# A change to a kernel

A Trainium2 kernel in raw Bass. Each change is traced through the code before it is run; then its result is given, and at the end why.

## The inputs

From the reference program:

~~~python
kernel_name = 'mk_decoder_postln_d2_seqx_r8_1e1409'
~~~

The reference program's inputs, by name, type and shape:

~~~text
x: float32 [32, 64, 256]
ctx_2048: float32 [32, 64, 256]
L0_attn_wq: float32 [2048, 256]
L0_attn_wk: float32 [512, 256]
L0_attn_wv: float32 [512, 256]
L0_attn_wo: float32 [256, 2048]
L0_xattn_w_in: float32 [192, 64]
L0_xattn_b_in: float32 [192]
L0_xattn_w_out: float32 [64, 64]
L0_xattn_b_out: float32 [64]
L0_xattn_w_ct: float32 [64, 64]
L0_xattn_b_ct: float32 [64]
L0_ffn_gate_w: float32 [256, 8]
L0_ffn_up_w: float32 [256, 1024]
L0_ffn_down_w: float32 [1024, 256]
L0_ffn_expert_weight: float32 [256, 256]
L0_ffn_ln_gamma: float32 [256]
L0_ffn_ln_beta: float32 [256]
L1_attn_w_qkv: float32 [256, 8192]
L1_attn_w_z: float32 [256, 4096]
L1_attn_w_b: float32 [256, 32]
L1_attn_w_a: float32 [256, 32]
L1_attn_conv_w: float32 [8192, 4]
L1_attn_dt_bias: float32 [32]
L1_attn_a_log: float32 [32]
L1_attn_norm_w: float32 [128]
L1_attn_w_out: float32 [4096, 256]
L1_xattn_gamma: float32 []
L1_ffn_gate_w: float32 [64, 256]
L1_ffn_w_gate: float32 [64, 96, 256]
L1_ffn_w_up: float32 [64, 96, 256]
L1_ffn_w_down: float32 [64, 256, 96]
~~~

## The kernel

This version passes the check below. Parts that the changes do not touch are left out, as marked.

~~~python
from contextlib import ExitStack
import concourse.bass as bass
import numpy as np
from concourse import mybir
F32 = mybir.dt.float32
BF16 = mybir.dt.bfloat16
ALU = mybir.AluOpType
ACT = mybir.ActivationFunctionType
AX = mybir.AxisListType
P = 128
D = 256
DC = D // P
SEQ = 64
NSEQ = 32
ROWS = SEQ * NSEQ
TILES = ROWS // P
LN_EPS = 1e-5
START = 1
class Mem:
    def __init__(self, nc, ctx, stage):
        self.nc, self.ctx, self.stage, self.used = nc, ctx, stage, []
        ctx.callback(self.clear)
    def clear(self):
        if self.used:
            self.nc.clear_and_free_semaphores(self.used)
            self.nc.all_engine_barrier()
    def sb(self, name, shape, dt=F32):
        return self.ctx.enter_context(self.nc.sbuf_tensor(f"{self.stage}_{name}", shape, dt))
    def ps(self, name, shape=(P, 512), dt=F32):
        return self.ctx.enter_context(self.nc.psum_tensor(f"{self.stage}_{name}", list(shape), dt))
    def sem(self, name, start=START):
        self.used.append(self.nc.alloc_semaphore(f"{self.stage}_{name}"))
        if start:
            self.nc.gpsimd.sem_inc(self.used[-1], start)
        return self.used[-1]
    def sems(self, name, n, start=START):
        return [self.sem(f"{name}{i}", start) for i in range(n)]
class NormSems:
    def __init__(self, m, u):
        self.r, self.st, self.mv, self.var, self.rstd, self.out = (
            m.sem(f"{name}{u}") for name in
            ("ln_r_ready", "ln_stats_ready", "ln_mean_ready", "ln_var_ready", "ln_rstd_ready", "ln_out_ready"))
def norm_stats(dve, s, r, st, mv, waiter, turn, n):
    for j in range(n):
        dve.wait_ge(s.r, START + turn * n + j + 1)
        dve.bn_stats(st[j], r[j]).then_inc(s.st, 1)
    for j in range(n):
        dve.wait_ge(s.st, START + turn * n + j + 1)
        dve.memset(waiter[:, j:j + 1], 0.0)
        dve.bn_aggr(mv[j], st[j]).then_inc(s.mv, 1)
def norm_rstd(pool, s, mv, var, eps, power, rstd, turn, n):
    for j in range(n):
        pool.wait_ge(s.mv, START + turn * n + j + 1)
        pool.tensor_tensor(var[j], mv[j][:, 1:2], eps, ALU.add).then_inc(s.var, 1)
    for j in range(n):
        pool.wait_ge(s.var, START + turn * n + j + 1)
        pool.tensor_tensor(rstd[j], var[j], power, ALU.pow).then_inc(s.rstd, 1)
def norm_apply(dve, s, out, r, mv, rstd, turn, n, done=None):
    for j in range(n):
        dve.wait_ge(s.rstd, START + turn * n + j + 1)
        dve.tensor_scalar(out[j], r[j], mv[j][:, 0:1], rstd[j], ALU.subtract, ALU.mult)\
           .then_inc(done or s.out, 1)
def stage_lightning(nc, src, dst, A):
    H, HKV, DH = 16, 4, P
    G = H // HKV
    TS = 2
    N = TS * P
    SLOTS = 2
    TURNS = ROWS // (N * SLOTS)
    QK = H + HKV
    GROUPS = QK // 2
    V0 = 1 + GROUPS
    S0 = V0 + TS
    O0 = S0 + TS * HKV // 2
    Y0 = O0 + TS * HKV
    FILLS = Y0 + 1
    LAG = 10
    with ExitStack() as ctx:
# ... lines 79 to 86 left out
        U = range(SLOTS)
# ... lines 88 to 266 left out
def stage_columns(nc, src, dst, ctxt, A, banded):
    H, DH = 8, 8
    T = D
    QB = T // P
    KB = T // P
    SLOTS = 2
    TURNS = TILES // SLOTS
    PER_SLOT = 2 * H
    UNITS = SLOTS * PER_SLOT
    PARTS = 3
    F16 = mybir.dt.float16
    CHUNKS = 4
    PER_CHUNK = PER_SLOT // CHUNKS
    AHEAD = 3
# ... lines 281 to 295 left out
    with ExitStack() as ctx:
        m = Mem(nc, ctx, "cb" if banded else "cf")
        U = range(SLOTS)
# ... lines 299 to 324 left out
        top = [m.sb(f"top{k_}", [P, QB]) for k_ in range(AHEAD)]
        prob = [m.sb(f"prob{k_}", [P, QB, T]) for k_ in range(AHEAD)]
# ... lines 327 to 336 left out
        mv = [m.sb(f"mv{u}", [P, 2]) for u in U]
        var = [m.sb(f"var{u}", [P, 1]) for u in U]
        rstd = [m.sb(f"rstd{u}", [P, 1]) for u in U]
        score = [m.ps(f"score{k_}") for k_ in range(AHEAD)]
        probT = [m.ps(f"probT{k_}") for k_ in range(2)]
        out = [m.ps(f"out{k_}") for k_ in range(2)]
        misc = m.ps("misc")
# ... lines 344 to 352 left out
        prob_ready = m.sem("prob_ready")
# ... lines 354 to 362 left out
        def unit(n):
            return n // PER_SLOT, n % PER_SLOT, n // H, n % H
        nc.all_engine_barrier()
        with nc.Block() as block:
# ... lines 367 to 383 left out
            def _(pe):
# ... lines 385 to 387 left out
                with pe.Fori(0, TURNS) as turn:
                    for what, n in events:
# ... lines 390 to 411 left out
                        elif what == "S":
                            u, j, _, _ = unit(n)
                            if j % PER_CHUNK == 0:
                                pe.wait_ge(qm_ready[u], START + turn * CHUNKS + j // PER_CHUNK + 1)
                            if banded and j == 0:
                                pe.wait_ge(k_ready[u], START + turn + 1)
                            pe.wait_ge(prob_ready, START + turn * UNITS + max(n - AHEAD + 1, 0))
                            b = score[n % AHEAD]
                            if banded:
                                pe.matmul(b[:, :], ident16[:, :], band16[:, :], start=True, stop=False, skip_group_check=True)
                            for i in range(QB):
# ... lines 423 to 426 left out
                        elif what == "T":
                            pe.wait_ge(prob_ready, START + turn * UNITS + n + 1)
                            pe.wait_ge(lo_ready, START + turn * UNITS + max(n - 1, 0))
                            for b in range(KB):
                                for i in range(QB):
# ... lines 432 to 434 left out
                        elif what == "V":
# ... lines 436 to 438 left out
                            if h == 0:
                                pe.wait_ge(osum_ready, START + turn * 4 + max(s - 1, 0))
                            pe.wait_ge(lo_ready, START + turn * UNITS + n + 1)
                            for i in range(QB):
# ... lines 443 to 459 left out
                        elif what == "O2" and banded:
                            pe.wait_ge(oT_ready[n], START + turn + 1)
                            pe.matmul(misc[:, T:2 * T], w["xa_wo"][:, :], oT[n][:, :], start=True, stop=True).then_inc(wo_filled[n], 1)
                        elif what == "O3" and banded:
                            pe.wait_ge(gated_ready[n], START + turn + 1)
                            pe.matmul(misc[:, 0:T], w["xa_wct"][:, :], gated[n][:, :], start=True, stop=True).then_inc(ct_filled[n], 1)
            @block.scalar
            def _(act):
                act.wait_ge(weights_in, START + 16 * len(loads))
                with act.Fori(0, TURNS) as turn:
                    for what, n in events:
# ... lines 471 to 474 left out
                        elif what == "E":
                            _, _, s, h = unit(n)
                            act.wait_ge(top_ready, START + turn * UNITS + n + 1)
                            act.wait_ge(probT_filled, START + turn * UNITS + max(n - AHEAD + 1, 0))
                            for i in range(QB):
                                last = act.activation(prob[n % AHEAD][:, i, :], score[n % AHEAD][:, i * T:i * T + T], ACT.Exp,
                                                      bias=top[n % AHEAD][:, i:i + 1], accum_out=den[s][:, h, i:i + 1])
                            last.then_inc(prob_ready, 1)
                        elif what == "T":
                            act.wait_ge(probT_filled, START + turn * UNITS + n + 1)
                            act.wait_ge(out_filled, START + turn * UNITS + max(n - AHEAD + 1, 0))
                            act.copy(hi[n % AHEAD][:, :, :].rearrange("p b t -> p (b t)"), probT[n % 2][:, :]).then_inc(hi_ready, 1)
                        elif what == "O1" and banded:
                            act.wait_ge(oT_filled[n], START + turn + 1)
# ... lines 489 to 493 left out
            def _(dve):
                dve.wait_ge(weights_in, START + 16 * len(loads))
                with dve.Fori(0, TURNS) as turn:
                    for what, n in events:
                        if what == "PV":
                            dve.wait_ge(v_filled[n], START + turn + 1)
                            flat = vf[n][:, :, :].rearrange("p b e -> p (b e)")
                            if banded:
                                dve.tensor_tensor(vf[n][:, :, :], misc[:, 0:T].rearrange("p (b e) -> p b e", b=KB),
                                                  bv[:, :].unsqueeze(1).broadcast_to([P, KB, P]), ALU.add).then_inc(v_ready[n], 1)
                            else:
                                dve.tensor_copy(flat, misc[:, 0:T]).then_inc(v_ready[n], 1)
                        elif what == "S":
                            dve.wait_ge(score_filled, START + turn * UNITS + n + 1)
                            dve.wait_ge(prob_ready, START + turn * UNITS + max(n - AHEAD + 1, 0))
                            dve.tensor_reduce(top[n % AHEAD][:, :], score[n % AHEAD][:, :].rearrange("p (i t) -> p i t", i=QB),
                                              AX.X, ALU.max, negate=True).then_inc(top_ready, 1)
                        elif what == "T":
                            dve.wait_ge(hi_ready, START + turn * UNITS + n + 1)
                            dve.tensor_tensor(lo[n % AHEAD][:, :, :].rearrange("p b t -> p (b t)"), probT[n % 2][:, :],
                                              hi[n % AHEAD][:, :, :].rearrange("p b t -> p (b t)"), ALU.subtract).then_inc(lo_ready, 1)
                        elif what == "N":
                            dve.wait_ge(out_filled, START + turn * UNITS + n * H + H)
                            dve.tensor_reduce(osum[n][:, :, :, :].rearrange("p i h d -> p (i h) d"),
                                              out[n % 2][:, 0:QB * H * PARTS * DH].rearrange("p (k c d) -> p k d c", c=PARTS, d=DH),
                                              AX.X, ALU.add).then_inc(osum_ready, 1)
                            dve.wait_ge(prob_ready, START + turn * UNITS + n * H + H)
                            dve.reciprocal(rden[n][:, :, :], den[n][:, :, :]).then_inc(rden_ready, 1)
                            dve.wait_ge(osum_ready, START + turn * 4 + n + 1)
# ... lines 523 to 576 left out
def stage_mlp(nc, src, dst, A):
    I, E = 1024, 8
    IC = I // P
    TS = 4
    N = TS * P
    SLOTS = 2
    TURNS = ROWS // (N * SLOTS)
    M0 = DC
    U0 = M0 + TS
    Y0 = U0 + IC
    FILLS = Y0 + TS
    LAG = 9
    steps = [(k, u) for s in range(FILLS + LAG) for u, k in ((0, s), (1, s - LAG)) if 0 <= k < FILLS]
    with ExitStack() as ctx:
        m = Mem(nc, ctx, "mlp")
        U = range(SLOTS)
# ... lines 593 to 603 left out
        top = [m.sb(f"top{u}", [P, TS, 8]) for u in U]
# ... lines 605 to 630 left out
        def bank_free(eng, k, u, turn):
            k -= 4
            if k < 0:
                return
            if k < M0:
                eng.wait_ge(xT_ready[u], START + turn * DC + k + 1)
            elif k < U0:
                eng.wait_ge(moe_ready[u], START + turn * TS + k - M0 + 1)
            elif k < Y0:
                eng.wait_ge(rl_ready[u], START + turn * IC + k - U0 + 1)
# ... lines 641 to 770 left out
def stage_moe(nc, src, dst, table, ys, A):
    E, K, FF, CAP = 64, 8, 96, 512
    QB = CAP // P
    PLACES = E * CAP
    NOWHERE = 1 << 20
    TS = 4
    N = TS * P
    BLOCKS = ROWS // N
# ... lines 779 to 781 left out
    with ExitStack() as outer:
# ... lines 783 to 787 left out
        AHEAD = 2
# ... lines 789 to 791 left out
        with ExitStack() as ctx:
# ... lines 793 to 800 left out
            before = m.sb("before", [P, TS + 1, E])
# ... lines 802 to 813 left out
            STEPS = 22 + 4 * TS
# ... lines 815 to 818 left out
                def _(sp):
                    for t, name in ((ident, "ident"), (triangle, "triangle"), (base, "queue_base"), (rowid, "row_id")):
                        sp.dma_start(t[:, :], A[name]).then_inc(weights_in, 16)
                    sp.dma_start(gate[:, :, :], A["moe_gateT"].rearrange("(c p) e -> p c e", p=P)).then_inc(weights_in, 16)
                    with sp.Fori(0, BLOCKS) as turn:
                        sp.wait_ge(done, START + turn)
                        sp.dma_start(xt[:, :, :], src[bass.ds(turn * N, N), :].rearrange("(t p) d -> p t d", p=P)).then_inc(x_in, 16)
# ... lines 826 to 847 left out
                def _(act):
                    with act.Fori(0, BLOCKS) as turn:
                        act.wait_ge(xT_filled, START + turn + 1)
                        act.wait_ge(logits_filled, START + turn)
                        for c in range(DC):
                            last = act.copy(xTt[:, c, :], pt[c][:, :])
                        last.then_inc(xT_ready, 1)
                        act.wait_ge(step, START + turn * STEPS + 2)
                        act.activation(expd[:, :, :], shifted[:, :, :], ACT.Exp).then_inc(exp_ready, 1)
# ... lines 857 to 862 left out
                        def chained(ins):
                            ins.then_inc(step, 1)
                            count[0] += 1
                            dve.wait_ge(step, START + turn * STEPS + count[0])
                        def wide(a):
                            return a[:, :].unsqueeze(2).broadcast_to([P, TS, E])
                        def flat(a):
                            return a[:, :, :].rearrange("p t e -> p (t e)")
# ... lines 871 to 956 left out
        with ExitStack() as ctx:
            m = Mem(nc, ctx, "exp")
            GROUP = 4
            TURNS = E // GROUP
            G = range(GROUP)
# ... lines 962 to 984 left out
                    def load(turn, e):
                        k = bass.ds(turn * GROUP + e, 1)
                        sp.dma_start(wg[e][:, :, :], A["moe_wgT"][k].rearrange("k (c p) f -> p (k c) f", p=P)).then_inc(w_in[e], 16)
                        sp.dma_start(wu[e][:, :, :], A["moe_wuT"][k].rearrange("k (c p) f -> p (k c) f", p=P)).then_inc(w_in[e], 16)
                        sp.dma_start(wd[e][:, :], A["moe_wdT"][k].rearrange("k f d -> (k f) d")).then_inc(w_in[e], 16)
                    def store(turn, e):
                        sp.wait_ge(y_ready[e], START + turn + 1)
                        sp.sem_inc(w_free, 1)
                        sp.dma_start(outputs[:, bass.ds((turn * GROUP + e) * QB, QB), :], y[e][:, :, :]).then_inc(stored[e], 16)
# ... lines 994 to 1050 left out
                    def rows_of(turn, e):
                        dve.tensor_scalar(cur[e][:, :], row_at[:, bass.ds((turn * GROUP + e) * QB, QB)], 1.0, None, ALU.mult).then_inc(cur_ready[e], 1)
# ... lines 1053 to 1077 left out
                def _(pool):
                    pool.wait_ge(clear, START + 1)
                    with pool.Fori(0, TURNS) as turn:
                        for e in G:
                            pool.wait_ge(cur_ready[e], START + turn + 1)
                            pool.wait_ge(x_filled[e], START + turn)
                            pool.sem_inc(bearer, 1)
                            for b in range(QB):
                                pool.indirect_dma_start(xg[e][:, b, :], None, src, bass.IndirectOffsetOnAxis(ap=cur[e][:, b:b + 1], axis=0),
                                                        bounds_check=ROWS - 1, oob_is_err=False).then_inc(g_in[e], 16)
        with ExitStack() as ctx:
            m = Mem(nc, ctx, "sum")
            SLOTS = AHEAD
            TURNS = TILES // SLOTS
            S = range(SLOTS)
# ... lines 1093 to 1107 left out
                def _(sp):
                    with sp.Fori(0, TURNS) as turn:
                        for u in S:
                            sp.wait_ge(stored[u], START + turn * 16)
                            sp.dma_start(x[u][:, :], src[bass.ds((turn * SLOTS + u) * P, P), :]).then_inc(x_in[u], 16)
                        for u in S:
                            sp.wait_ge(ln[u].out, START + turn + 1)
                            sp.dma_start(dst[bass.ds((turn * SLOTS + u) * P, P), :], out[u][:, :]).then_inc(stored[u], 16)
                    for u in S:
                        sp.wait_ge(stored[u], START + TURNS * 16)
                @block.vector
                def _(dve):
                    def addresses(turn, u):
                        dve.tensor_scalar(cur[u][:, :], where[:, bass.ds(turn * SLOTS + u, 1), :].rearrange("p t k -> p (t k)"), 1.0, None, ALU.mult)\
                           .then_inc(cur_ready[u], 1)
# ... lines 1123 to 1144 left out
                def _(pool):
                    with pool.Fori(0, TURNS) as turn:
                        for u in S:
                            pool.wait_ge(cur_ready[u], START + turn + 1)
                            pool.wait_ge(ln[u].r, START + turn)
                            pool.sem_inc(bearer, 1)
                            for k in range(K):
                                pool.indirect_dma_start(yg[u][:, k, :], None, ys, bass.IndirectOffsetOnAxis(ap=cur[u][:, k:k + 1], axis=0),
                                                        bounds_check=PLACES - 1, oob_is_err=False).then_inc(g_in[u], 16)
                        for u in S:
                            norm_rstd(pool, ln[u], [mv[:, u, :]], [var[:, u:u + 1]], eps[:, :], power[:, :], [rstd[:, u:u + 1]], turn, 1)
def stage_delta(nc, src, dst, scan, A):
    NK, NV, DH, KS = 16, 32, P, 4
    REP = NV // NK
    TS = 4
    N = TS * P
    UNITS = ROWS // N
    S = N // SEQ
    PAIRS = REP * TS
    LEVELS = 6
    FEATS = 2 + 2 * REP
    NORM_EPS = 1e-6
    with ExitStack() as outer:
# ... lines 1168 to 1176 left out
        with ExitStack() as ctx:
# ... lines 1178 to 1196 left out
            with nc.Block() as block:
# ... lines 1198 to 1232 left out
                def _(act):
# ... lines 1234 to 1241 left out
                    act.activation(eb[:, :, :], ab[:, :, 0:NV], ACT.Exp, scale=-1.0).then_inc(eb_ready, 1)
                    act.activation(rate[:, :], alog[:, :], ACT.Exp).then_inc(rate_ready, 1)
                    act.wait_ge(step, START + 3)
                    act.activation(ey[:, :, :], yabs[:, :, :], ACT.Exp, scale=-1.0).then_inc(ey_ready, 1)
                    act.wait_ge(ey_ready, START + 1)
                    act.wait_ge(consts, START + 1)
# ... lines 1248 to 1264 left out
                    def chained(ins):
                        ins.then_inc(step, 1)
                        count[0] += 1
                        dve.wait_ge(step, START + count[0])
# ... lines 1269 to 1284 left out
                def _(pool):
                    pool.memset(power[:, :], -0.5)
                    pool.memset(root[:, :], 0.5)
                    pool.memset(minus1[:, :], -1.0)
                    pool.memset(per_dim[:, :], float(DH) ** -2)
                    pool.memset(shrink[:, :], float(DH) ** -0.5)
                    pool.memset(eps[:, :], LN_EPS)
                    pool.memset(eps6[:, :], NORM_EPS)
                    pool.memset(ones[:, :], 1.0).then_inc(consts, 1)
        with ExitStack() as ctx:
            m = Mem(nc, ctx, "head")
            J = range(2)
# ... lines 1297 to 1301 left out
            after = m.sb("after", [P, SEQ])
# ... lines 1303 to 1308 left out
            kq = m.sb("kq", [P, 2, N])
            kq2, o2 = m.sb("kq2", [P, 2, N]), m.sb("o2", [P, REP, N])
            vu = m.sb("vu", [P, REP, N])
            zs = [m.sb(f"zs{j}", [P, TS, REP, DH]) for j in J]
            sums = [m.sb(f"sums{j}", [P, 2, TS]) for j in J]
            knrm, qnrm, kinv, qinv, qroot, klen = (m.sb(n, [P, TS]) for n in ("knrm", "qnrm", "kinv", "qinv", "qroot", "klen"))
            qfac = [m.sb(f"qfac{j}", [P, TS]) for j in range(UNITS)]
            qscale = [m.sb(f"qscale{j}", [P, TS]) for j in range(UNITS)]
            cc = m.sb("cc", [P, REP, TS])
            F, Fs = (m.sb(n, [P, REP, TS, SEQ]) for n in ("F", "Fs"))
            mT = m.sb("mT", [P, PAIRS, P])
# ... lines 1320 to 1323 left out
            V = [m.sb(f"V{j}", [P, REP, TS, DH]) for j in J]
            V16 = [m.sb(f"V16{j}", [P, REP, TS, DH], BF16) for j in J]
            Ti, Tt, Xs = (m.sb(n, [P, PAIRS, SEQ], BF16) for n in ("Ti", "Tt", "Xs"))
            U = m.sb("U", [P, REP, TS, DH])
# ... lines 1328 to 1335 left out
            FEAT = {"K": slice(DH, 2 * DH), "Q": slice(0, DH), "V0": slice(2 * DH, 3 * DH), "V1": slice(3 * DH, 4 * DH),
# ... lines 1337 to 1348 left out
            og_ready, summed = m.sem("og_ready"), m.sem("summed")
# ... lines 1350 to 1354 left out
            cur_ready, gdiff_ready, gcap_ready, ex_ready, bcur_ready, wo_ready = (
                m.sem(n) for n in ("cur_ready", "gdiff_ready", "gcap_ready", "ex_ready", "bcur_ready", "wo_ready"))
            cleared, w_free = m.sem("cleared"), m.sem("w_free")
            FILLS = ("K", "Q", "V0", "KT", "V1", "QT", "KK", "Z0", "VT0", "Z1", "VT1")
            RING = len(FILLS)
            CONV = ("K", "Q", "V0", "V1")
            TAP = {"K": 1, "Q": 0, "V0": 2, "V1": 3}
            STAGES = ("U0", "R0", "C0", "R1", "C1", "O", "OT")
            def window(n, tail, chain, head):
                out = []
                tails = {0: ["U0"], 1: ["R0"], 2: ["C0"], 3: ["R1"], 4: ["C1"], 5: ["O"], 7: ["OG"], 8: ["OT"], 10: ["Y0"], 11: ["Y1"]}
                for tick in range(2 * LEVELS):
                    lvl = tick // 2
                    if chain:
                        if tick % 2 == 0:
                            out.append(("X", n + 1, lvl))
                        else:
                            if 1 <= lvl < LEVELS - 1:
                                out.append(("T", n + 1, lvl))
                            out.append(("TT", n + 1, lvl))
                    if tail:
                        out += [(s, n, 0) for s in tails.get(tick, [])]
                        if n == 0 and tick == 6:
                            out.append(("W", 0, 0))
                    if head and tick < RING:
                        out.append((FILLS[tick], n + 2, tick))
                    if head and n == 1 and tick == 4:
                        out.append(("G", UNITS, 0))
                    if head and n == 1 and tick == 10:
                        out.append(("E", UNITS, 0))
                return out
            opening = [("G", 0, 0), ("E", 0, 0)] + [(f, 0, a) for a, f in enumerate(FILLS)] + window(-1, False, True, True)
            body = [e for n in range(UNITS) for e in window(n, True, True, True)]
            closing = [e for n in range(UNITS) for e in window(n, True, n + 1 < UNITS, n + 2 < UNITS) if e[0] not in ("G", "E")]
            def at(turn, per, n, count):
                return START + turn * (UNITS * per) + max(n * per + count, 0)
            def stage(turn, n, name, h):
                return at(turn, 2 * len(STAGES), n, 2 * STAGES.index(name) + h + 1)
            def fill(turn, n, name):
                return at(turn, RING, n, FILLS.index(name) + 1)
            def bank_of(n, a):
                return ring[(n * RING + a) % 2]
            def sides():
                return (slice(0, SEQ), slice(SEQ, P))
            def per_seq(a):
                return a.rearrange("p h t i -> p (h t) i")
            def fill_read(eng, turn, n, a):
# ... lines 1402 to 1405 left out
                if name in CONV:
                    eng.wait_ge(tapped, at(turn, 12, n, 3 * CONV.index(name) + 3))
                elif name in ("KT", "QT"):
                    eng.wait_ge(squared, at(turn, 2, n, 1 + (name == "QT")))
                elif name == "KK":
                    eng.wait_ge(att_ready, at(turn, 1, n, 1))
                elif name in ("Z0", "Z1"):
                    eng.wait_ge(zs_ready, at(turn, 2, n, 1 + (name == "Z1")))
                else:
                    eng.wait_ge(v_ready, at(turn, REP, n, 1 + (name == "VT1")))
            nc.all_engine_barrier()
            with nc.Block() as block:
                @block.sync
                def _(sp):
# ... lines 1420 to 1424 left out
                    def loads(turn, first):
# ... lines 1426 to 1434 left out
                        for f in ("K", "Q", "V0", "V1", "Z"):
                            if not first:
                                sp.wait_ge(filled, START + turn * (UNITS * RING) - RING + FILLS.index("Z1" if f == "Z" else f) + 1)
                                sp.sem_inc(w_free, 1)
                            sp.dma_start(w[:, :, FEAT[f]], columns[:, :, FEAT[f]]).then_inc(w_in[f], 16)
# ... lines 1440 to 1451 left out
                def _(pe):
                    def bear(bank):
                        pe.matmul(bank[0:SEQ, 0:1], eye16[:, :], eye16[:, 0:1], start=True, stop=True)
                    def pair_products(bank, left, right):
                        for p in range(PAIRS):
                            for side in sides():
                                last = pe.matmul(bank[side, p * SEQ:p * SEQ + SEQ], left[side, p, :], right[side, p, :], start=True, stop=True)
                        return last
                    def steps(turn, events):
                        for what, n, a in events:
# ... lines 1462 to 1529 left out
                            elif what in STAGES:
                                for h in range(REP):
# ... lines 1532 to 1540 left out
                                    elif what in ("C0", "C1"):
                                        pe.wait_ge(rest_ready, at(turn, 2 * REP, n, (what == "C1") * REP + h + 1))
                                        left, right = inverse[j], rest
                                    elif what in ("R1", "O"):
                                        pe.wait_ge(better, at(turn, 2 * REP, n, (what == "O") * REP + h + 1))
                                        left, right = plus[j] if what == "R1" else att[j], U
                                    else:
                                        pe.wait_ge(og_ready, at(turn, REP, n, h + 1))
                                    for t in range(TS):
                                        cols = slice(t * P, t * P + P)
# ... lines 1551 to 1573 left out
                def _(act):
                    def silu_of(turn, n, f):
                        c = CONV.index(f)
                        out = {"K": kq[:, 0, :], "Q": kq[:, 1, :], "V0": vu[:, 0, :], "V1": vu[:, 1, :]}[f]
                        act.wait_ge(tapped, at(turn, 12, n, 3 * c + 3))
                        act.wait_ge(filled, fill(turn, n - 1, {"V0": "VT0", "V1": "VT1"}.get(f, "KK")))
                        act.activation(out, cb[c % 2][:, :], ACT.Silu).then_inc(silued, 1)
                    def steps(turn, events):
                        for what, n, a in events:
# ... lines 1583 to 1585 left out
                            if what == "E":
                                act.wait_ge(F_ready, at(turn, 1, n, 0))
                                act.wait_ge(gcap_ready, START + turn + n // UNITS + 1)
                                act.activation(ex[:, :, :, :], gi[:, :, :, :], ACT.Exp).then_inc(ex_ready, 1)
                            elif what in CONV:
                                c = CONV.index(what)
                                if n % UNITS == 0 and c == 0:
                                    act.wait_ge(taps_in, START + (turn + n // UNITS) * 16 + 16)
                                act.wait_ge(filled, fill(turn, n, what))
                                act.wait_ge(silued, at(turn, 4, n, c - 1))
                                act.activation(cb[c % 2][:, :], b[:, :], ACT.Copy, scale=taps[:, TAP[what], KS - 1:KS]).then_inc(scaled, 1)
                                if what in ("Q", "V0"):
                                    silu_of(turn, n, CONV[c - 1])
                            elif what in ("KT", "QT"):
                                act.wait_ge(filled, fill(turn, n, what))
                                i = int(what == "QT")
                                for t in range(TS):
                                    last = act.activation(kq2[:, i, t * P:t * P + P], b[:, t * P:t * P + P], ACT.Square, accum_out=sums[j][:, i, t:t + 1])
                                last.then_inc(squared, 1)
                                silu_of(turn, n, "V0" if what == "KT" else "V1")
                            elif what in ("Z0", "Z1"):
                                i = int(what == "Z1")
                                act.wait_ge(filled, fill(turn, n, what))
                                act.wait_ge(og_ready, at(turn, REP, n - 1, 0))
                                act.activation(zs[j][:, 2 * i:2 * i + 2, :, :].rearrange("p t h e -> p (t h e)"), b[:, :], ACT.Silu).then_inc(zs_ready, 1)
                            elif what == "T":
                                act.wait_ge(t_filled, at(turn, LEVELS - 2, n, a))
                                act.copy(Ti[:, :, :].rearrange("p q i -> p (q i)"), bt[:, :]).then_inc(t_ready, 1)
                            elif what == "TT":
# ... lines 1615 to 1617 left out
                                else:
                                    act.wait_ge(u_filled, stage(turn, n - 2, "C1", 1))
                                    for side in sides():
                                        last = act.copy(inverse[j][side, :, side], btt[side, :].rearrange("p (q i) -> p q i", i=SEQ))
                                    last.then_inc(tt_ready, 1)
                            elif what == "U0":
                                for h in range(REP):
                                    act.wait_ge(u_filled, stage(turn, n, "U0", h))
                                    act.copy(U[:, h, :, :].rearrange("p t e -> p (t e)"), bu[h][:, :]).then_inc(u0_ready, 1)
                            elif what == "O":
# ... lines 1628 to 1633 left out
                            elif what == "OT":
                                for h in range(REP):
                                    act.wait_ge(u_filled, stage(turn, n, "OT", h))
                                    act.wait_ge(y_filled, at(turn, 2, n, 0))
                                    act.copy(ogT[:, h, :, :].rearrange("p t i -> p (t i)"), bu[h][:, :]).then_inc(ogT_ready, 1)
# ... lines 1639 to 1649 left out
                def _(dve):
                    def by_seq(a):
                        return a[:, :].rearrange("p (s i) -> p s i", i=SEQ)
                    def current(cur, every, turn, sem):
                        for h in range(REP):
                            heads = bass.ds(turn * REP + h, 1)
                            last = dve.tensor_scalar(cur[:, h, :], every[:, :, heads].rearrange("p t h -> p (t h)"), 1.0, None, ALU.mult)
                        last.then_inc(sem, 1)
                    def steps(turn, events):
                        for what, n, a in events:
# ... lines 1660 to 1662 left out
                            if what == "G":
                                k = turn + n // UNITS
                                dve.wait_ge(gdiff_ready, START + k)
                                current(gcur, gsum, k, cur_ready)
                                dve.wait_ge(gdiff_ready, START + k + 1)
                                flat = per_seq(gi[:, :, :, :])
                                dve.tensor_tensor(flat, flat, cap[:, :].unsqueeze(1).broadcast_to([P, REP * TILES, SEQ]), ALU.min).then_inc(gcap_ready, 1)
                            elif what == "E":
                                dve.wait_ge(cc_ready, at(turn, 1, n, 0))
# ... lines 1672 to 1682 left out
                            elif what == "KK":
                                prod = b[:, :].rearrange("p (t k i) -> p t k i", t=TS, k=2)
                                dve.wait_ge(filled, fill(turn, n, what))
                                dve.wait_ge(Fs_ready, at(turn, 1, n, 1))
                                dve.wait_ge(plus_ready, at(turn, 1, n, 0))
                                for side in sides():
                                    for h in range(REP):
                                        last = dve.tensor_tensor(mT[side, h * TS:h * TS + TS, side], prod[side, :, 0, :], Fs[side, h, :, :], ALU.mult)
                                last.then_inc(mT_ready, 1)
                                dve.wait_ge(u_filled, stage(turn, n - 2, "O", 1))
                                for side in sides():
                                    for h in range(REP):
                                        last = dve.tensor_tensor(att[j][side, h * TS:h * TS + TS, side], prod[side, :, 1, :], F[side, h, :, :], ALU.mult)
                                last.then_inc(att_ready, 1)
                            elif what in ("VT0", "VT1"):
                                h = int(what == "VT1")
# ... lines 1699 to 1701 left out
                                dve.tensor_tensor(V[j][:, h, :, :], b[:, :].rearrange("p (t e) -> p t e", t=TS),
                                                  klen[:, :].unsqueeze(2).broadcast_to([P, TS, DH]), ALU.mult).then_inc(v_ready, 1)
                            elif what == "X":
                                dve.wait_ge(x_filled, at(turn, LEVELS, n, a + 1))
                                dve.tensor_tensor((Ti if a == 0 else Xs)[:, :, :], bx[:, :].rearrange("p (q i) -> p q i", i=SEQ),
                                                  join[:, a, :].unsqueeze(1).broadcast_to([P, PAIRS, SEQ]), ALU.mult).then_inc(x_ready, 1)
                            elif what in ("R0", "R1"):
                                for h in range(REP):
# ... lines 1710 to 1719 left out
                            elif what == "OG":
                                for h in range(REP):
                                    dve.wait_ge(rr_ready, at(turn, REP, n, h + 1))
                                    dve.wait_ge(zs_ready, at(turn, 2, n, 2))
                                    for t in range(TS):
                                        last = dve.scalar_tensor_tensor(out=og[:, h, t, :], in0=bu[h][:, t * P:t * P + P], scalar=rr[:, h, t:t + 1],
                                                                        in1=zs[j][:, t, h, :], op0=ALU.mult, op1=ALU.mult)
                                    last.then_inc(og_ready, 1)
                            elif what in ("Y0", "Y1"):
                                f = int(what == "Y1")
# ... lines 1730 to 1747 left out
                def _(pool):
                    small = [P, TS]
                    def steps(turn, events):
                        for what, n, a in events:
                            j = n % 2
                            if what == "G":
# ... lines 1754 to 1757 left out
                                pool.tensor_tensor(flat, flat, gcur[:, :, :].rearrange("p h t -> p (h t)").unsqueeze(2).broadcast_to([P, REP * TILES, SEQ]),
                                                   ALU.subtract).then_inc(gdiff_ready, 1)
                            elif what == "KT":
                                if n % UNITS == 0:
# ... lines 1762 to 1834 left out
                def _(sp):
                    sp.dma_start(x[:, :, :], src.rearrange("(t p) d -> p t d", p=P)).then_inc(x_in, 16)
                    for t in tiles:
                        sp.wait_ge(ln.out, START + t + 1)
                        sp.dma_start(dst[t * P:t * P + P, :], x[:, t, :]).then_inc(stored, 16)
                    sp.wait_ge(stored, START + TILES * 16)
                @block.vector
                def _(dve):
                    dve.wait_ge(x_in, START + 16)
                    for t in tiles:
                        dve.tensor_tensor(acc[:, t, :], acc[:, t, :], x[:, t, :], ALU.add).then_inc(ln.r, 1)
                    rows, stats, means = [acc[:, t, :] for t in tiles], [st[:, t, :] for t in tiles], [mv[:, t, :] for t in tiles]
                    norm_stats(dve, ln, rows, stats, means, waiter, 0, TILES)
                    norm_apply(dve, ln, [x[:, t, :] for t in tiles], rows, means, [rstd[:, t:t + 1] for t in tiles], 0, TILES)
                @block.gpsimd
                def _(pool):
                    norm_rstd(pool, ln, [mv[:, t, :] for t in tiles], [var[:, t:t + 1] for t in tiles], eps[:, :],
                              power[:, :], [rstd[:, t:t + 1] for t in tiles], 0, TILES)
def constants():
# ... lines 1854 to 1857 left out
    c["cos"] = np.tile(np.concatenate([cos, cos]), (1, 8)).astype(np.float32)
    c["sin"] = np.tile(np.concatenate([sin, -sin]), (1, 8)).astype(np.float32)
# ... lines 1860 to 1862 left out
    c["decay"] = np.tile(decay.transpose(1, 0, 2).reshape(SEQ, -1), (2, 1))
# ... lines 1864 to 1866 left out
    c["cap"] = np.tile(np.where(i[None, :] >= i[:, None], 1e30, -1e30).astype(np.float32), (2, 1))
    c["eye"] = np.tile(np.eye(SEQ, dtype=np.float32), (2, 1))
    c["after"] = np.tile((i[None, :] > i[:, None]).astype(np.float32), (2, 1))
    joins = [(i[:, None] >> lvl) % 2 * ((i[:, None] >> lvl) == (i[None, :] >> lvl) + 1) + np.eye(SEQ) for lvl in range(6)]
    c["join"] = np.tile(np.concatenate(joins, axis=1).astype(np.float32), (2, 1))
    c["queue_base"] = np.tile((4 * np.arange(64) + 1).astype(np.float32), (P, 1))
# ... lines 1873 to 1878 left out
def layout(a):
    def pair(w):
        out = np.zeros((P, P), w.dtype)
        out[0:SEQ, 0:SEQ] = out[SEQ:P, SEQ:P] = w
        return out
    def column(b):
        return np.tile(np.reshape(b, (-1, 1)), (P // np.size(b), 1))
    w_in, b_in = a["L0_xattn_w_in"], a["L0_xattn_b_in"]
    w, wz, taps = a["L1_attn_w_qkv"], a["L1_attn_w_z"], a["L1_attn_conv_w"]
    NKEY = 16 * P
# ... lines 1889 to 1893 left out
    return {
        "gd_w": gd_w, "gd_taps": gd_taps, "gd_wb": a["L1_attn_w_b"], "gd_wa": a["L1_attn_w_a"],
        "gd_dt": np.tile(a["L1_attn_dt_bias"], (P, 1)), "gd_alog": np.tile(a["L1_attn_a_log"], (P, 1)),
# ... lines 1897 to 1901 left out
        "ln_gamma": np.tile(a["L0_ffn_ln_gamma"], (P, 1)), "ln_beta": np.tile(a["L0_ffn_ln_beta"], (P, 1)),
        "xa_wq": pair(w_in[0:64].T), "xa_wk": pair(w_in[64:128].T), "xa_wv": pair(w_in[128:192].T),
        "xa_wo": pair(a["L0_xattn_w_out"].T), "xa_wct": pair(a["L0_xattn_w_ct"]),
        "xa_bq": column(b_in[0:64]), "xa_bk": column(b_in[64:128]), "xa_bv": np.tile(b_in[None, 128:192], (P, 2)),
# ... lines 1906 to 1908 left out
def build(nc, arrays):
    A = {name: nc.dram_tensor(name, list(a.shape), mybir.dt.from_np(a.dtype), kind="ExternalInput").ap()
         for name, a in arrays.items()}
    out = nc.dram_tensor("out", [ROWS, D], F32, kind="ExternalOutput").ap()
    x = [A["x"]] + [nc.dram_tensor(f"x{n}", [ROWS, D], F32).ap() for n in range(1, 6)] + [out]
    scan = nc.dram_tensor("scan", [32, ROWS], F32).ap()
    table = nc.dram_tensor("table", [64 * 512, 1], mybir.dt.uint32).ap()
    ys = nc.dram_tensor("ys", [64 * 512, D], F32).ap()
# ... lines 1917 to 1922 left out
def kernel(**inputs):
    from concourse import bacc
    from concourse.bass_utils import run_bass_kernel_spmd
    a = {name: np.asarray(value) for name, value in inputs.items()}
    arrays = {"x": a["x"].reshape(ROWS, D), "ctxt": a["ctx_2048"].reshape(ROWS, D), **layout(a), **constants()}
    arrays = {name: np.ascontiguousarray(value) for name, value in arrays.items()}
    nc = bacc.Bacc("TRN2", target_bir_lowering=False, num_devices=1)
    build(nc, arrays)
    results = run_bass_kernel_spmd(nc, [arrays], core_ids=[0]).results
    return results[0]["out"].reshape(NSEQ, SEQ, D)
~~~

## The check

Each version is built for the chip and then run in the instruction-level simulator with its race detector on. The run must end, and the outputs must be finite and agree with the reference within bounds. A version can fail by a data race, a semaphore race, a deadlock, NaN or inf, wrong values, a read of memory that it has not written, or a refusal by the build. The simulator fills memory that was never written with NaN and refuses most reads of bytes that still belong to an earlier tile. The race detector takes semaphore waits and drains, with what follows from them, as order. Queue order serves between TensorE's matmuls and transposes, except in the row-tile case below; on another engine it does not order a compute instruction's write after an earlier compute instruction's read, whatever the distance. It also counts as data races, when nothing orders them, two engines on one PSUM bank and 32-partition quadrant, reads included; two matmuls from different row tiles of one tiling mode into one bank and quadrant; and two Pool instructions in which different Q7 cores both read or both write the same 16 partitions, the cores being counted from each operand's start partition. A wait on an engine's compute instruction covers its earlier compute instructions. Most reads of SBUF or PSUM bytes last written under another tensor's name are refused, padding included.

## Change 1, to the kernel above

~~~diff
--- before.py
+++ after.py
@@ -337,7 +337,7 @@
         mv = [m.sb(f"mv{u}", [P, 2]) for u in U]
         var = [m.sb(f"var{u}", [P, 1]) for u in U]
         rstd = [m.sb(f"rstd{u}", [P, 1]) for u in U]
-        score = [m.ps(f"score{k_}") for k_ in range(AHEAD)]
+        score = [m.ps(f"score{k_}") for k_ in range(2)]
         probT = [m.ps(f"probT{k_}") for k_ in range(2)]
         out = [m.ps(f"out{k_}") for k_ in range(2)]
         misc = m.ps("misc")
@@ -415,8 +415,8 @@
                                 pe.wait_ge(qm_ready[u], START + turn * CHUNKS + j // PER_CHUNK + 1)
                             if banded and j == 0:
                                 pe.wait_ge(k_ready[u], START + turn + 1)
-                            pe.wait_ge(prob_ready, START + turn * UNITS + max(n - AHEAD + 1, 0))
-                            b = score[n % AHEAD]
+                            pe.wait_ge(prob_ready, START + turn * UNITS + max(n - 1, 0))
+                            b = score[n % 2]
                             if banded:
                                 pe.matmul(b[:, :], ident16[:, :], band16[:, :], start=True, stop=False, skip_group_check=True)
                             for i in range(QB):
@@ -477,7 +477,7 @@
                             act.wait_ge(top_ready, START + turn * UNITS + n + 1)
                             act.wait_ge(probT_filled, START + turn * UNITS + max(n - AHEAD + 1, 0))
                             for i in range(QB):
-                                last = act.activation(prob[n % AHEAD][:, i, :], score[n % AHEAD][:, i * T:i * T + T], ACT.Exp,
+                                last = act.activation(prob[n % AHEAD][:, i, :], score[n % 2][:, i * T:i * T + T], ACT.Exp,
                                                       bias=top[n % AHEAD][:, i:i + 1], accum_out=den[s][:, h, i:i + 1])
                             last.then_inc(prob_ready, 1)
                         elif what == "T":
@@ -506,7 +506,7 @@
                         elif what == "S":
                             dve.wait_ge(score_filled, START + turn * UNITS + n + 1)
                             dve.wait_ge(prob_ready, START + turn * UNITS + max(n - AHEAD + 1, 0))
-                            dve.tensor_reduce(top[n % AHEAD][:, :], score[n % AHEAD][:, :].rearrange("p (i t) -> p i t", i=QB),
+                            dve.tensor_reduce(top[n % AHEAD][:, :], score[n % 2][:, :].rearrange("p (i t) -> p i t", i=QB),
                                               AX.X, ALU.max, negate=True).then_inc(top_ready, 1)
                         elif what == "T":
                             dve.wait_ge(hi_ready, START + turn * UNITS + n + 1)
@@ -1309,7 +1309,7 @@
             kq = m.sb("kq", [P, 2, N])
             kq2, o2 = m.sb("kq2", [P, 2, N]), m.sb("o2", [P, REP, N])
             vu = m.sb("vu", [P, REP, N])
-            zs = [m.sb(f"zs{j}", [P, TS, REP, DH]) for j in J]
+            zs = [m.sb(f"zs{j}", [P, TS, REP, DH]) for j in range(UNITS)]
             sums = [m.sb(f"sums{j}", [P, 2, TS]) for j in J]
             knrm, qnrm, kinv, qinv, qroot, klen = (m.sb(n, [P, TS]) for n in ("knrm", "qnrm", "kinv", "qinv", "qroot", "klen"))
             qfac = [m.sb(f"qfac{j}", [P, TS]) for j in range(UNITS)]
@@ -1358,8 +1358,10 @@
             FILLS = ("K", "Q", "V0", "KT", "V1", "QT", "KK", "Z0", "VT0", "Z1", "VT1")
             RING = len(FILLS)
             CONV = ("K", "Q", "V0", "V1")
+            SILU_AT = {"Q": "K", "V0": "Q", "KT": "V0", "QT": "V1"}
             TAP = {"K": 1, "Q": 0, "V0": 2, "V1": 3}
             STAGES = ("U0", "R0", "C0", "R1", "C1", "O", "OT")
+            FILL_FIRST = (8,)
             def window(n, tail, chain, head):
                 out = []
                 tails = {0: ["U0"], 1: ["R0"], 2: ["C0"], 3: ["R1"], 4: ["C1"], 5: ["O"], 7: ["OG"], 8: ["OT"], 10: ["Y0"], 11: ["Y1"]}
@@ -1372,20 +1374,21 @@
                             if 1 <= lvl < LEVELS - 1:
                                 out.append(("T", n + 1, lvl))
                             out.append(("TT", n + 1, lvl))
-                    if tail:
-                        out += [(s, n, 0) for s in tails.get(tick, [])]
-                        if n == 0 and tick == 6:
-                            out.append(("W", 0, 0))
-                    if head and tick < RING:
-                        out.append((FILLS[tick], n + 2, tick))
-                    if head and n == 1 and tick == 4:
+                    fill_ = [(FILLS[tick], n + 2, tick)] if head and tick < RING else []
+                    late = [(s, n, 0) for s in tails.get(tick, [])] if tail else []
+                    out += fill_ + late if tick in FILL_FIRST else late + fill_
+                    if tail and n == 0 and tick == 6:
+                        out.append(("W", 0, 0))
+                    if head and n == 1 and tick == 0:
                         out.append(("G", UNITS, 0))
+                    if head and n == 1 and tick == 7:
+                        out.append(("GC", UNITS, 0))
                     if head and n == 1 and tick == 10:
                         out.append(("E", UNITS, 0))
                 return out
-            opening = [("G", 0, 0), ("E", 0, 0)] + [(f, 0, a) for a, f in enumerate(FILLS)] + window(-1, False, True, True)
+            opening = [("G", 0, 0), ("GC", 0, 0), ("E", 0, 0)] + [(f, 0, a) for a, f in enumerate(FILLS)] + window(-1, False, True, True)
             body = [e for n in range(UNITS) for e in window(n, True, True, True)]
-            closing = [e for n in range(UNITS) for e in window(n, True, n + 1 < UNITS, n + 2 < UNITS) if e[0] not in ("G", "E")]
+            closing = [e for n in range(UNITS) for e in window(n, True, n + 1 < UNITS, n + 2 < UNITS) if e[0] not in ("G", "GC", "E")]
             def at(turn, per, n, count):
                 return START + turn * (UNITS * per) + max(n * per + count, 0)
             def stage(turn, n, name, h):
@@ -1594,21 +1597,20 @@
                                 act.wait_ge(filled, fill(turn, n, what))
                                 act.wait_ge(silued, at(turn, 4, n, c - 1))
                                 act.activation(cb[c % 2][:, :], b[:, :], ACT.Copy, scale=taps[:, TAP[what], KS - 1:KS]).then_inc(scaled, 1)
-                                if what in ("Q", "V0"):
-                                    silu_of(turn, n, CONV[c - 1])
                             elif what in ("KT", "QT"):
                                 act.wait_ge(filled, fill(turn, n, what))
                                 i = int(what == "QT")
                                 for t in range(TS):
                                     last = act.activation(kq2[:, i, t * P:t * P + P], b[:, t * P:t * P + P], ACT.Square, accum_out=sums[j][:, i, t:t + 1])
                                 last.then_inc(squared, 1)
-                                silu_of(turn, n, "V0" if what == "KT" else "V1")
                             elif what in ("Z0", "Z1"):
                                 i = int(what == "Z1")
                                 act.wait_ge(filled, fill(turn, n, what))
-                                act.wait_ge(og_ready, at(turn, REP, n - 1, 0))
-                                act.activation(zs[j][:, 2 * i:2 * i + 2, :, :].rearrange("p t h e -> p (t h e)"), b[:, :], ACT.Silu).then_inc(zs_ready, 1)
-                            elif what == "T":
+                                act.wait_ge(og_ready, at(turn, REP, n - 3, 0))
+                                act.activation(zs[n % UNITS][:, 2 * i:2 * i + 2, :, :].rearrange("p t h e -> p (t h e)"), b[:, :], ACT.Silu).then_inc(zs_ready, 1)
+                            if what in SILU_AT:
+                                silu_of(turn, n, SILU_AT[what])
+                            if what == "T":
                                 act.wait_ge(t_filled, at(turn, LEVELS - 2, n, a))
                                 act.copy(Ti[:, :, :].rearrange("p q i -> p (q i)"), bt[:, :]).then_inc(t_ready, 1)
                             elif what == "TT":
@@ -1664,7 +1666,8 @@
                                 k = turn + n // UNITS
                                 dve.wait_ge(gdiff_ready, START + k)
                                 current(gcur, gsum, k, cur_ready)
-                                dve.wait_ge(gdiff_ready, START + k + 1)
+                            elif what == "GC":
+                                dve.wait_ge(gdiff_ready, START + turn + n // UNITS + 1)
                                 flat = per_seq(gi[:, :, :, :])
                                 dve.tensor_tensor(flat, flat, cap[:, :].unsqueeze(1).broadcast_to([P, REP * TILES, SEQ]), ALU.min).then_inc(gcap_ready, 1)
                             elif what == "E":
@@ -1686,13 +1689,13 @@
                                 dve.wait_ge(Fs_ready, at(turn, 1, n, 1))
                                 dve.wait_ge(plus_ready, at(turn, 1, n, 0))
                                 for side in sides():
-                                    for h in range(REP):
-                                        last = dve.tensor_tensor(mT[side, h * TS:h * TS + TS, side], prod[side, :, 0, :], Fs[side, h, :, :], ALU.mult)
+                                    last = dve.tensor_tensor(mT[side, :, side].rearrange("p (h t) i -> p h t i", h=REP),
+                                                             prod[side, :, 0, :].unsqueeze(1).broadcast_to([SEQ, REP, TS, SEQ]), Fs[side, :, :, :], ALU.mult)
                                 last.then_inc(mT_ready, 1)
                                 dve.wait_ge(u_filled, stage(turn, n - 2, "O", 1))
                                 for side in sides():
-                                    for h in range(REP):
-                                        last = dve.tensor_tensor(att[j][side, h * TS:h * TS + TS, side], prod[side, :, 1, :], F[side, h, :, :], ALU.mult)
+                                    last = dve.tensor_tensor(att[j][side, :, side].rearrange("p (h t) i -> p h t i", h=REP),
+                                                             prod[side, :, 1, :].unsqueeze(1).broadcast_to([SEQ, REP, TS, SEQ]), F[side, :, :, :], ALU.mult)
                                 last.then_inc(att_ready, 1)
                             elif what in ("VT0", "VT1"):
                                 h = int(what == "VT1")
@@ -1723,7 +1726,7 @@
                                     dve.wait_ge(zs_ready, at(turn, 2, n, 2))
                                     for t in range(TS):
                                         last = dve.scalar_tensor_tensor(out=og[:, h, t, :], in0=bu[h][:, t * P:t * P + P], scalar=rr[:, h, t:t + 1],
-                                                                        in1=zs[j][:, t, h, :], op0=ALU.mult, op1=ALU.mult)
+                                                                        in1=zs[n % UNITS][:, t, h, :], op0=ALU.mult, op1=ALU.mult)
                                     last.then_inc(og_ready, 1)
                             elif what in ("Y0", "Y1"):
                                 f = int(what == "Y1")
~~~

### Trace

1. The hunks, in diff order.
- Columns: `score` goes from 3 PSUM banks to 2. The PE wait on `prob_ready` tightens from `n - AHEAD + 1` to `n - 1`, and PE, ACT and DVE index `n % 2`.
- Delta: `zs` goes from 2 to `UNITS` buffers.
- Delta: `SILU_AT` and `FILL_FIRST` are new. `window` swaps fill and tail at tick 8, moves "W" after the fill, moves "G" to tick 0 and adds "GC" at tick 7. `opening` and `closing` follow.
- ACT: the silu calls are gathered, and the `og_ready` wait for Z becomes `n - 3`.
- DVE: G is split into G and GC. The KK products are merged over h, and OG reads `zs[n % UNITS]`.

2. Are two score banks protected? PE S(n) waits for `prob_ready` >= START + turn*64 + max(n-1, 0), so exps 0..n-2 are done.
- n=0 and n=1 at turn 0 need nothing, and their banks 0 and 1 are fresh.
- n=2 needs one exp, E(0), the last reader of bank 0. n=63 needs 62, so E(61) is done and bank 1 is free.
- Turn 1, n=0 needs 64, so all of the last turn is done.
- E(n-2) itself waits for `top_ready` >= n-1, so the DVE reduce of n-2 has also finished. Neither a data race nor a bank conflict remains here.

3. Do the other score indices agree? PE writes `score[n % 2]`, DVE reduces `score[n % 2]` and ACT reads `score[n % 2]`. `top` and `prob` stay on three slots with their old waits: DVE S(n) needs E(n-3), and ACT E(n) needs T(n-3). Bank count is 2+2+2+1 = 7 of 8, so space closes.

4. Can the tighter wait deadlock? E(n-2) needs `top_ready` n-1 and `probT_filled` n-4, meaning T(n-5) at most. Neither comes from S(n). DVE S(n-2) needs only `score_filled` n-1 and E(n-5). A remaining danger is an ACT event placed before E(n-2) that needs a PE event placed after S(n). The construction of `events` is left out, so this is not settled by print. If E(n-2) precedes S(n) in the shared list, each new wait points backwards.

5. `zs`: each buffer is 4*2*128*4 = 4096 B, so growth is 8 KiB per partition. Several outer allocations are left out, so a total cannot be formed. UNITS = 2048/512 = 4.
- Fill units n run 2..5 in a body turn. Z for n=2 waits START + turn*8 + max(-2, 0), so every OG of the last turn is finished; the prior user of `zs[2]` was last turn's unit 2.
- n=4 waits turn*8 + 2, so OG of unit 0 is done, which frees `zs[0]`. n=5 waits turn*8 + 4, so OG(1) is done.
- Next turn's units 0 and 1 read `zs[0]` and `zs[1]`, just what n=4 and n=5 wrote. OG waits for `zs_ready` of both halves.
- The opening fills `zs[0]` and `zs[1]` before any read. WAR and RAW both close.

6. Silu calls. Before, Q gave K, V0 gave Q, KT gave V0 and QT gave V1. `SILU_AT` holds the same four pairs, and each call still follows the event's own ACT work. Could the broken `elif` chain run an event twice? The second chain starts at "T" and "TT", which are absent from the first chain's printed branches. The count and order of `silued` are unchanged, so `cb` waits match.

7. Tick 8 now lists VT0(n+2) before OT(n). PE, ACT, DVE and Pool steps all take events from these lists. `filled` counts fills only, and the stage semaphore counts stages only, so neither sequence changes its own order. DVE VT0 needs the fill and `klen`, neither made by OT. OT needs `og_ready`, made at tick 7. No cycle appears. "W" at tick 6 follows the KK fill and still precedes Y0 at tick 10. Its body is left out.

8. G and GC. In body turn t, G has n=4, so k = t+1. DVE waits for `gdiff_ready` >= START + k, meaning Pool finished with the previous `gcur`, then writes `gcur` and increments `cur_ready`. GC waits START + t + 1 + 1, which equals the old START + k + 1, before the min on `gi`. In the opening, n=0 and turn 0 give START + 1. ACT E then waits `gcap_ready` START + t + 2. GC at tick 7 precedes E at tick 10, and `closing` drops all three names together. Counts balance.

9. Could G at tick 0 hang? DVE no longer blocks in G, so its tap work continues. Pool blocks at its G until its operands arrive. The source of `gi` and the lines at the head of `loads` are left out. The printed weight loads for the next turn wait on unit 3's fills: V1 is at tick 4, Z1 at tick 9. The old DVE blocked at tick 4, so its `gi` input could not depend on Z1. The new DVE reaches its own wait for G's result, in GC, only at tick 7, and its KK waits for `Fs_ready` at tick 6; both are later. A Pool blocked from tick 0 delays all its work behind G, KT first; of what KT makes, `Fs_ready` is needed by KK at tick 6 and `klen` by VT0 at tick 8. No printed line gives a cycle, although a hidden consumer of Pool output before tick 5 would matter.

10. KK merge. `mT` is [128, 8, 128]; `mT[side, :, side]` is [64, 8, 64], split as h=2, t=4, and the index h*4+t equals the old slice `h * TS:h * TS + TS`. `prod[side, :, 0, :]` is [64, 4, 64], repeated over h by step 0. `Fs[side]` is [64, 2, 4, 64]. Three free dimensions remain; the Trainium skill's page on DVE scalar operands and state describes the tensor-tensor layout as three 3-D patterns, so the operands fit. Is the PSUM operand legal? The skill's PSUM page allows at most one VectorE tensor input from PSUM, and here only `prod` is in PSUM. Output is SBUF, and start partitions are 0 or 64 on all operands.

11. KK waits are kept: `filled`, `Fs_ready` and `plus_ready` before `mT`; `u_filled` of O for n-2 before `att[j]`. The increment sits on the second side's instruction, and a wait on it covers the earlier side. Values equal the old ones element for element. The diagonal blocks alone are written, as before.

12. Weighing. The riskiest new access is the PE write to `score[n % 2]`, closed by `pe.wait_ge(prob_ready, START + turn * UNITS + max(n - 1, 0))`. The four-deep `zs` closes with `at(turn, REP, n - 3, 0)`. What remains is a hang through unseen `events` or `loads` order, and space for 8 KiB, neither supported by a printed line. The forecast is that the version passes.

Verdict before the run: it passes the check (chance of passing: 80 in 100).

### Result

The version passed the check.

## Why change 1 passed

A near version deadlocked:

~~~text
DeadlockException: Deadlock detected!
simulate(): machine quiescent with 16 timeline(s) still parked — deadlock:
  Core 0: ACT waits for DVE, DVE waits for ACT.
  The program has branches, so an instruction said to be still to come may never run.
  Core 0: ACT is stuck at I-7019 (EventSemaphore, just before kernel.py:1583): head_conv_tapped (Sem126) is 10 and must be >= 13. DVE I-8019 (TensorScalarPtr, kernel.py:1683) would add 1, but DVE is stuck at it; 86 more instructions would add to it.
[cut]
~~~

From that version to this one (the hunks that bear on the fault; 5 others are left out):

~~~diff
--- before.py
+++ after.py
@@ -1356,13 +1356,14 @@
                 m.sem(n) for n in ("cur_ready", "gdiff_ready", "gcap_ready", "ex_ready", "bcur_ready", "wo_ready"))
             cleared, w_free = m.sem("cleared"), m.sem("w_free")
-            FILLS = ('K', 'Z0', 'Q', 'KT', 'V0', 'QT', 'KK', 'Z1', 'V1', 'VT0', 'VT1')
+            FILLS = ("K", "Q", "V0", "KT", "V1", "QT", "KK", "Z0", "VT0", "Z1", "VT1")
             RING = len(FILLS)
             CONV = ("K", "Q", "V0", "V1")
-            SILU_AT = {"Q": "K", "V0": "Q", "V1": "V0", "Z1": "V1"}
+            SILU_AT = {"Q": "K", "V0": "Q", "KT": "V0", "QT": "V1"}
             TAP = {"K": 1, "Q": 0, "V0": 2, "V1": 3}
             STAGES = ("U0", "R0", "C0", "R1", "C1", "O", "OT")
+            FILL_FIRST = (8,)
             def window(n, tail, chain, head):
                 out = []
-                tails = {0: ['U0'], 1: ['R0'], 2: ['C0'], 3: ['R1'], 4: ['C1'], 5: ['O'], 7: ['OG'], 8: ['OT'], 10: ['Y0'], 11: ['Y1']}
+                tails = {0: ["U0"], 1: ["R0"], 2: ["C0"], 3: ["R1"], 4: ["C1"], 5: ["O"], 7: ["OG"], 8: ["OT"], 10: ["Y0"], 11: ["Y1"]}
                 for tick in range(2 * LEVELS):
                     lvl = tick // 2
~~~

The silu calls are the place that the near version broke. `silu_of` makes ACT wait for `at(turn, 12, n, 3 * c + 3)` on `tapped`. For V1, c = 3, so unit 0 needs START + 12 = 13. Those taps evidently follow ACT's own scaled copy, which ends in `.then_inc(scaled, 1)`; the DVE lines that make them are left out. The silu must therefore come in ACT's list after the V1 copy.

This version keeps `FILLS` with V1 at index 4 and QT at index 5, and `SILU_AT` has `"QT": "V1"`. The copy is issued first. K, Q and V0 are likewise served at Q, V0 and KT, each one event later.

The near version had Z1 at index 7, V1 at index 8 and `"Z1": "V1"`. ACT reached the V1 silu one event before its V1 copy. The message shows `head_conv_tapped` at 10 = START + 9: the three taps each of K, Q and V0 were done, and 13 was needed. DVE stood at I-8019, which would add 1. The message does not name what that instruction awaits; it is likely `scaled` from the V1 copy queued behind ACT's wait.

The deciding rule comes from the code: a wait must not stand on an engine ahead of that engine's own instruction on which the awaited increment depends. The message confirms the mutual wait.

The trace in hindsight. The forecast was right. Step 6 decided it: the four pairs of `SILU_AT` equal the old calls, and `FILLS` is not altered. It never set the index of V1 (4) against that of QT (5), which is the ordering the near version broke. Step 2 has false numbers: in `stage_columns`, `UNITS` is SLOTS * PER_SLOT = 2 * 16 = 32, not 64. The last S is n=31, which needs 30 exps and so has E(29) done for bank 1, and turn 1, n=0 needs 32. Its conclusion that two banks are protected still holds.

Steps 4, 7 and 9 rested on left-out lines: the making of `events`, the needs of VT0 and the body of W, and Pool's work together with the head of `loads`. The pass settles, for the simulator, the doubts about a hang there, the 8 KiB of `zs` in step 5 and the build's acceptance of the merged operands in step 10. Behaviour on the chip is not run.

To carry over. When calls that wait on another engine's result are moved into a table keyed by event, check for each pair that the key's event comes after the event in which the waiting engine issues the work that result depends on.
